# A change to a kernel

A Trainium2 kernel in raw Bass. Each change is traced through the code before it is run; then its result is given, and at the end why.

## The inputs

From the reference program:

~~~python
kernel_name = 'mk_adaln_attn_ffn_d1_seqx_r4_2db937'
~~~

The reference program's inputs, by name, type and shape:

~~~text
x: float32 [32, 64, 1024]
cond_128: float32 [32, 128]
fside_S_0: float32 [64]
L0_cond_W0: float32 [128, 128]
L0_cond_b0: float32 [128]
L0_cond_W1: float32 [128, 128]
L0_cond_b1: float32 [128]
L0_cond_W2: float32 [128, 8]
L0_cond_b2: float32 [8]
L0_cond_weight: float32 [8, 64, 64, 1]
L0_cond_bias_k: float32 [8, 64]
L0_attn_w_attn: float32 [3072, 1024]
L0_attn_w_proj: float32 [1024, 1024]
L0_attn_adapter_wte: float32 [10, 1024]
L0_attn_gating: float32 [1]
L0_cond2_weight: float32 [64, 16, 9]
L0_cond2_c_weight: float32 [64, 128]
L0_ffn_W_base: float32 [1024, 1024]
L0_ffn_b_base: float32 [1024]
L0_ffn_W_router: float32 [8, 1024]
L0_ffn_A: float32 [8, 16, 1024]
L0_ffn_B: float32 [8, 1024, 16]
~~~

## The kernel

This version passes the check below. Parts that the changes do not touch are left out, as marked.

~~~python
from contextlib import ExitStack
import numpy as np
import concourse.bass as bass
from concourse import mybir
F32 = mybir.dt.float32
F32R = mybir.dt.float32r
U32 = mybir.dt.uint32
ALU = mybir.AluOpType
ACT = mybir.ActivationFunctionType
AX = mybir.AxisListType.X
ds = bass.ds
P = 128
NB, NC, L = 32, 64, 1024
TOK = NB * NC
HD = 32
GH = P // HD
NG = L // P
UT = 512
# ... lines 19 to 21 left out
KC = L // P
NP = NB // 2
NA = 10
NE, RANK = 8, 16
NM = 8
# ... lines 27 to 29 left out
NF = L + NE * RANK + NE
# ... lines 31 to 34 left out
Q_, K_, V_ = 0, 1, 2
DMA_RING = 1024
def wait(eng, sem, value):
    if not isinstance(value, int) or value > 0:
# ... lines 39 to 46 stand in the diff
        def sem(name):
            return ctx.enter_context(nc.semaphore(name))
        condT = sb("m_condT", [P, NB])
        w0 = sb("m_w0", [P, P])
        w1 = sb("m_w1", [P, P])
        w2 = sb("m_w2", [P, NM])
# ... lines 53 to 70 stand in the diff
        soft_exp = sem("m_soft_exp")
        att_tr = sem("m_att_tr")
# ... lines 73 to 125 stand in the diff
                act.wait_ge(mlp_mm, n + 1)
# ... lines 127 to 147 stand in the diff
            dve.tensor_scalar(att[:], bank[0][0:NB, 128:128 + NM], stat[:, 0:1], None, ALU.subtract).then_inc(soft, 1)
            dve.wait_ge(soft_exp, 1)
            dve.reduce_sum(stat[:, 1:2], att[:], AX).then_inc(soft, 1)
            dve.wait_ge(soft, 3)
            dve.reciprocal(stat[:, 2:3], stat[:, 1:2]).then_inc(soft, 1)
# ... lines 153 to 179 stand in the diff
        wtehi_f = wtehi[:, :, :].bitcast(F32)
        cosT = sb("a_cos", [P, NC])
        sinT = sb("a_sin", [P, NC])
# ... lines 183 to 185 left out
        qr = sb("a_qr", [P, UT])
# ... lines 187 to 193 left out
        stat = sb("a_stat", [P, 2, 3, 8])
# ... lines 195 to 199 left out
        akbd = sb("a_akbd", [P, GH, NA])
        avbd = sb("a_avbd", [P, P])
        ysb = sb("a_ysb", [P, UT])
        bS, bPT, bY, bAD, bQ, bK, bV = bank[0:2], bank[2], bank[3], bank[4], bank[5], bank[6], bank[7]
# ... lines 204 to 214 stand in the diff
        rot_step = sem("a_rot_step")
        kbd_set = sem("a_kbd_set")
        vT_copied = sem("a_vT_copied")
# ... lines 218 to 247 left out
        NCONST, NCLEAR = 6, 7
        block = ctx.enter_context(nc.Block())
        def phases(eng, step, tail):
            step(0, 0)
            with eng.Fori(0, NG - 1) as g:
                for u in range(1, NU):
                    step(g, u)
                step(g + 1, 0)
            for u in range(1, NU):
                step(NG - 1, u)
            tail()
        def first(g, u):
            return isinstance(g, int) and g == 0 and u == 0
        def refill(g, u):
            return u == NU - 1 and not (isinstance(g, int) and g == NG - 1)
        @block.sync
        def _(sp):
# ... lines 265 to 278 stand in the diff
                    for x in (Q_, K_, V_):
                        sp.wait_ge(w_lo[x], g + 1)
                    sp.dma_start(wst[:], d["wqkvT"][ds(g + 1, 1)].rearrange("a p k x c -> p (a k) x c")
                                 ).then_inc(w_in, 16)
            def tail():
                store(NG - 1, NU - 1)
                sp.wait_ge(y_out, 16 * NG * NU)
            phases(sp, step, tail)
        @block.gpsimd
        def _(pool):
            for t in (kbd, vbd, aprob, avbd, akbd):
                pool.memset(t[:], 0.0).then_inc(cleared, 1)
            for t in (wtehi, wtelo):
# ... lines 292 to 299 stand in the diff
                wait(pe, aT_copied, m)
                wait(pe, pT_copied, 2 * m)
                for s in range(UP):
                    for b in range(2):
                        mm = pe.matmul(bS[s // 2][NC * b:NC * b + NC, (s % 2) * GH * NC:(s % 2 + 1) * GH * NC],
                                       qr[:, (2 * s + b) * NC:(2 * s + b + 1) * NC],
                                       kbd[:, 2 * s + b, :, :].rearrange("p h k -> p (h k)"), start=True, stop=True)
                    if s % 2:
                        mm.then_inc(scores, 1)
            def attend_ascores(m, groups):
# ... lines 310 to 317 stand in the diff
                for i in range(UP):
                    tr = pe.transpose(bS[0][:, i * P:(i + 1) * P], aprob[:, i, :, :].rearrange("p h a -> p (h a)"),
# ... lines 320 to 328 left out
            def attend_values(m, groups):
# ... lines 330 to 334 left out
                for s in range(UP):
                    if s % 2 == 0:
                        pe.wait_ge(pT_copied, 2 * m + s // 2 + 1)
                    for b in range(2):
                        for hp in range(2):
                            mm = pe.matmul(bY[2 * HD * hp:2 * HD * (hp + 1), (2 * s + b) * NC:(2 * s + b + 1) * NC],
# ... lines 341 to 343 left out
            def project(x, dst, g, u):
                pe.wait_ge(w_lo[x], g + 1)
                for c in range(KC):
                    for i, (w, z) in enumerate(split_passes(whi, wlo, zhi, zlo)):
                        mm = pe.matmul(dst[:], w[:, c, x, :], z[:, c, u * UT:(u + 1) * UT],
                                       start=(c == 0 and i == 0), stop=(c == KC - 1 and i == 2))
                mm.then_inc(mm_done[x], 1)
            def step(g, u):
# ... lines 352 to 357 left out
                wait(pe, turned[K_], n)
                project(K_, bK, g, u)
                wait(pe, turned[Q_], n)
                project(Q_, bQ, g, u)
                if att:
                    attend_transposes(n - 1)
# ... lines 364 to 369 stand in the diff
                            mm = pe.matmul(bAD[:, 0:2 * P], a[:, c, :], w[:, c, K_:V_ + 1, :].rearrange("p x c -> p (x c)"),
                                           start=(c == 0 and i == 0), stop=(c == KC - 1 and i == 2))
                    mm.then_inc(akv_mm, 1)
# ... lines 373 to 380 left out
                if u == 0:
                    pe.transpose(bAD[:, AKT:AKT + NA], akv[:, 0:P], ident[0:NA, 0:NA]).then_inc(ak_tr, 1)
# ... lines 383 to 390 left out
        def _(act):
# ... lines 392 to 394 left out
            def split_hi(x, g, n):
                act.wait_ge(w_in, 16 * g + 16)
                wait(act, mm_done[x], n)
                if x != Q_:
                    wait(act, akv_mm, g)
                act.activation(whi[:, :, x, :], wst[:, :, x, :], ACT.Copy).then_inc(w_hi[x], 1)
# ... lines 401 to 417 left out
            def step(g, u):
# ... lines 419 to 461 left out
                for b in range(2):
                    for h in range(2):
                        cp = act.activation(
                            vbd[NC * h:NC * (h + 1), :, b, :, HD * h:HD * (h + 1)],
                            bV[NC * b:NC * (b + 1), :].rearrange("p (s a h e) -> p s a h e", s=UP, a=2, h=2)[:, :, :, h, :],
                            ACT.Copy)
                cp.then_inc(vbd_set, 1)
            def tail():
                m = NG * NU - 1
# ... lines 471 to 478 stand in the diff
            dve.wait_ge(wte_hi, 1)
            dve.tensor_tensor(wtelo[:, :, 0:NA], wte[:], wtehi_f[:, :, 0:NA], ALU.subtract).then_inc(wte_lo, 1)
            def split_lo(x, g, n):
                dve.wait_ge(w_hi[x], g + 1)
                wait(dve, mm_done[x], n)
                if x != Q_:
                    wait(dve, akv_mm, g)
                dve.tensor_tensor(wlo[:, :, x, :], wst[:, :, x, :], whi_f[:, :, x, :], ALU.subtract
                                  ).then_inc(w_lo[x], 1)
# ... lines 488 to 504 left out
                def spread(t, k):
                    return stat[:, t, k, :].rearrange("p (a b) -> p a b", b=1).broadcast_to([P, 8, NC])
# ... lines 507 to 540 left out
            def step(g, u):
                n = NU * g + u
                if not first(g, u):
                    attend_softmax(n - 1)
                rotate(K_, bK, kr, n, ((kbd_set, n),), n)
                if refill(g, u):
                    split_lo(K_, g + 1, n + 1)
                rotate(Q_, bQ, qr, n, ((scores, 2 * n), (ascores, n)), n)
# ... lines 549 to 556 stand in the diff
        def sb(name, shape, dt=F32):
# ... lines 558 to 566 stand in the diff
        wflo = sb("f_wflo", [P, KC, NF], F32R)
        NST = 3
        loraB = sb("f_loraB", [P, L])
# ... lines 570 to 574 left out
        condT = sb("f_condT", [P, NB])
        cwT = sb("f_cwT", [P, NC])
        fside = sb("f_fside", [P, NC])
        ones = sb("f_ones", [P, P])
# ... lines 579 to 583 left out
        x1b = sb("f_x1b", [P, L])
        XW = PH + L + PH
        x4 = sb("f_x4", [P, 2, 2, XW])
        wst = [x4[:].rearrange("p b h t -> p (b h t)")[:, i * NF:(i + 1) * NF] for i in range(NST)]
# ... lines 588 to 590 left out
        osb = sb("f_osb", [P, L])
        lg = sb("f_lg", [P, NE])
        top = sb("f_top", [P, 8])
# ... lines 594 to 597 left out
        hwT = sb("f_hwT", [P, P])
        consts = sem("f_consts")
        cleared = sem("f_cleared")
        w_in = [sem(f"f_w_in{i}") for i in range(NST)]
        w_hi = sem("f_w_hi")
        w_lo = sem("f_w_lo")
        prods = sem("f_prods")
# ... lines 605 to 608 left out
        y_lo = sem("f_y_lo")
        x_in = sem("f_x_in")
        proj_mm = sem("f_proj_mm")
        x1_set = sem("f_x1_set")
# ... lines 613 to 619 left out
        route = sem("f_route")
        route_exp = sem("f_route_exp")
        hw_set = sem("f_hw_set")
# ... lines 623 to 625 left out
        out_set = sem("f_out_set")
        stored = sem("f_stored")
        NCONST = 8
        NX4 = 16
# ... lines 630 to 643 stand in the diff
                name, c, _, _, n = weights[i]
                wait(sp, w_lo, i - NST + 1)
                sp.dma_start(wst[i % NST][:, 0:n], d[name][c]).then_inc(w_in[i % NST], 16)
            def load_y(p):
                wait(sp, y_lo, p)
                sp.dma_start(yst[:], y_dram[ds(p, 1)].rearrange("a p k t -> p (a k) t")).then_inc(y_in, 16)
            def load_x(p):
                wait(sp, x1_set, p)
                sp.dma_start(xt[:], d["x"][ds(p * 2, 2)].rearrange("b c l -> (b c) l")).then_inc(x_in, 16)
            def spread(p):
                sp.wait_ge(x1_set, p + 1)
                wait(sp, conv_mm, 2 * p)
                if isinstance(p, int) and p == 0:
                    sp.wait_ge(w_lo, NW)
                for b in range(2):
                    for h in range(2):
                        for f in range(PH):
                            r = b * NC + h * HC
                            sp.dma_start(x4[HC * f:HC * (f + 1), b, h, PH - f:PH - f + L], x1[r:r + HC, :]
                                         ).then_inc(x4_in, 16)
            def store(p):
                sp.wait_ge(out_set, p + 1)
                sp.dma_start(out[ds(p * 2, 2)].rearrange("b c l -> (b c) l"), osb[:]).then_inc(stored, 16)
# ... lines 667 to 670 left out
            for dst, src in ((loraB, "loraB"), (toep, "toep"), (bbase, "bbase"), (ident, "ident"), (iota, "iota"),
                             (condT, "condT"), (cwT, "cwT"), (fside, "fside")):
                sp.dma_start(dst[:], d[src]).then_inc(consts, 16)
# ... lines 674 to 692 stand in the diff
            pool.wait_ge(w_lo, NW)
            pool.memset(x4[:, :, :, 0:1], 0.0).then_inc(cleared, 1)
            pool.memset(x4[:, :, :, PH + L:PH + L + 1], 0.0).then_inc(cleared, 1)
            pool.wait_ge(consts, 16 * NCONST)
            def add_bias(p):
# ... lines 698 to 704 stand in the diff
            pe.wait_ge(consts, 16 * NCONST)
# ... lines 706 to 724 stand in the diff
                for k in range(2):
                    for b in range(2):
                        for h in range(2):
                            for j in range(3):
                                t = PH * (P * k + j)
                                o = (2 * k + b) * 256 + h * P
# ... lines 731 to 770 stand in the diff
                act.wait_ge(y_in, 16 * (p + 1))
                wait(act, proj_mm, p)
                act.activation(yhi[:], yst[:], ACT.Copy).then_inc(y_hi, 1)
            def split_conv(p):
                act.wait_ge(conv_set, 2 * (p + 1))
                wait(act, ffn_mm, p)
                act.activation(chi[:], ct[:], ACT.Copy).then_inc(c_hi, 1)
            def route_and_copy(p):
                act.wait_ge(route, ROUTE_EXP + ROUTE_ALL * p)
                act.activation(rs[:, 1:2], rs[:, 0:1], ACT.Exp).then_inc(route_exp, 1)
                act.wait_ge(hw_tr, p + 1)
                wait(act, lora_mm, p)
                act.activation(hwT[:], bT[:, 0:P], ACT.Copy).then_inc(hwT_set, 1)
            for i, (_, c, hi, _, n) in enumerate(weights):
                act.wait_ge(w_in[i % NST], 16 * (i // NST + 1))
                act.activation(hi[:, c, :], wst[i % NST][:, 0:n], ACT.Copy).then_inc(w_hi, 1)
                if i == 0:
                    split_y(0)
# ... lines 789 to 800 stand in the diff
                dve.wait_ge(y_hi, p + 1)
                wait(dve, proj_mm, p)
                dve.tensor_tensor(ylo[:], yst[:], yhi[:].bitcast(F32), ALU.subtract).then_inc(y_lo, 1)
            def residual(p):
                dve.wait_ge(proj_mm, p + 1)
                dve.wait_ge(x_in, 16 * (p + 1))
                wait(dve, x1b_set, p)
                wait(dve, x4_in, 16 * NX4 * p)
                dve.tensor_tensor(x1[:], bP[:], xt[:], ALU.add).then_inc(x1_set, 1)
            def add_context(p):
                wait(dve, c_lo, p)
                for k in range(2):
                    dve.wait_ge(conv_mm, 2 * p + k + 1)
                    for b in range(2):
                        o = (2 * k + b) * 256
                        bias = ctxb[:, ds(p * P + b * NC, NC)].rearrange("p (h a o) -> p h a o", h=2, a=1)
                        for h in range(2):
                            op = dve.tensor_tensor(
                                ct[:, PH * k:PH * (k + 1), b * NC + h * HC:b * NC + (h + 1) * HC],
                                bC[:, o + h * P:o + (h + 1) * P].rearrange("p (q o) -> p q o", q=PH),
                                bias[:, h, :, :].broadcast_to([P, PH, HC]), ALU.add)
                    op.then_inc(conv_set, 1)
            def split_conv(p):
                dve.wait_ge(c_hi, p + 1)
                wait(dve, ffn_mm, p)
                dve.tensor_tensor(clo[:], ct[:], chi[:].bitcast(F32), ALU.subtract).then_inc(c_lo, 1)
            def router(p):
                base = ROUTE_ALL * p
                count = [0]
                def then(ins):
                    ins.then_inc(route, 1)
# ... lines 832 to 840 stand in the diff
                then(dve.max_index(topi[:], top[:], lg[:]))
                then(dve.tensor_copy(rs[:, 4:6], topi[:, 0:2]))
                dve.wait_ge(route_exp, p + 1)
                then(dve.tensor_scalar(rs[:, 2:3], rs[:, 1:2], 1.0, None, ALU.add))
# ... lines 845 to 847 left out
                for k in range(2):
                    then(dve.tensor_scalar(we[:, k, :], iota[:], rs[:, 4 + k:5 + k], rs[:, 6 + k:7 + k],
                                           ALU.is_equal, ALU.mult))
                then(dve.tensor_tensor(we[:, 2, :], we[:, 0, :], we[:, 1, :], ALU.add))
# ... lines 852 to 865 stand in the diff
                wait(dve, ctx_mm, i - 1)
                dve.tensor_tensor(cols, condT[:, 8 * i:8 * i + 8].rearrange("p (b a) -> p b a", a=1).broadcast_to([P, 8, NC]),
                                  cwT[:].rearrange("p (a o) -> p a o", a=1).broadcast_to([P, 8, NC]), ALU.mult
# ... lines 869 to 875 stand in the diff
                dve.wait_ge(w_hi, i + 1)
                dve.tensor_tensor(lo[:, c, :], wst[i % NST][:, 0:n], hi[:, c, :].bitcast(F32), ALU.subtract
                                  ).then_inc(w_lo, 1)
                if i == 0:
                    split_y(0)
            dve.wait_ge(ctx_set, TOK // 512)
# ... lines 882 to 901 stand in the diff
    with ExitStack() as ctx:
        with ExitStack() as front:
# ... lines 904 to 912 stand in the diff
    angle = np.outer(np.arange(NC, dtype=np.float32), theta).astype(np.float32)
    cos = np.cos(angle).astype(np.float32).T
    sin = np.sin(angle).astype(np.float32).T
    q, k = np.arange(P)[:, None] % NC, np.arange(NC)[None, :]
    return {
        "cos": np.tile(np.concatenate([cos, cos], 0), (GH, 1)),
        "sin": np.tile(np.concatenate([-sin, sin], 0), (GH, 1)),
        "mask": np.where(k <= q, 0.0, -1e30).astype(np.float32),
        "ident": np.eye(P, dtype=np.float32),
        "iota": np.tile(np.arange(NE, dtype=np.float32), (P, 1)),
    }
def layouts(v):
    w = v["L0_cond2_weight"]
    toep = np.zeros((P, 6, P), np.float32)
    for h in range(2):
        for j in range(3):
            for f in range(PH):
                for q in range(PH):
                    tap = PH * (j - 1) + f - q + TAPS // 2
                    if 0 <= tap < TAPS:
                        for gr in range(HC // CG):
                            o = h * HC + gr * CG
# ... lines 935 to 947 stand in the diff
        "wprojT": v["L0_attn_w_proj"].T.reshape(KC, P, L),
        "wffnT": last.T.reshape(2, P, PH, NF).transpose(0, 2, 1, 3).reshape(KC, P, NF),
        "loraB": v["L0_ffn_B"].transpose(0, 2, 1).reshape(NE * RANK, L),
# ... lines 951 to 968 left out
~~~

## The check

Each version is built for the chip and then run in the instruction-level simulator with its race detector on. The run must end, and the outputs must be finite and agree with the reference within bounds. A version can fail by a data race, a semaphore race, a deadlock, NaN or inf, wrong values, a read of memory that it has not written, or a refusal by the build. The simulator fills memory that was never written with NaN and refuses most reads of bytes that still belong to an earlier tile.

## Change 1, to the kernel above

~~~diff
--- before.py
+++ after.py
@@ -39,8 +39,11 @@
         eng.wait_ge(sem, value)
 def split_passes(hi_l, lo_l, hi_r, lo_r):
     return ((hi_l, hi_r), (hi_l, lo_r), (lo_l, hi_r))
-def mix_phase(nc, d, bank, zhi, zlo, zhi_f):
+def mix_phase(nc, d, bank, zhi, zlo, zhi_f, first_weights):
+    wst, whi, wlo, whi_f, w_in, w_hi, w_lo = first_weights
     NX = 4
+    NZ = 2
+    DC = 3
     with ExitStack() as ctx:
         def sb(name, shape, dt=F32):
             return ctx.enter_context(nc.sbuf_tensor(name, shape, dt))
@@ -53,18 +56,23 @@
         b0 = sb("m_b0", [P, 1])
         b1 = sb("m_b1", [P, 1])
         b2 = sb("m_b2", [1, NM])
-        ones = sb("m_ones", [1, NB])
+        biask = sb("m_biask", [NM, NC])
+        ones = sb("m_ones", [NM, P])
         ident = sb("m_ident", [NB, NB])
-        mixw = sb("m_mixw", [NM, NC, NC + 1])
+        mixw = sb("m_mixw", [P, NC // 2, NC])
         h0 = sb("m_h0", [P, NB])
         h1 = sb("m_h1", [P, NB])
         att = sb("m_att", [NB, NM])
         stat = sb("m_stat", [NB, 4])
-        attT = sb("m_attT", [NM, NB])
-        aggT = sb("m_aggT", [NC + 1, NB, NC])
-        xbuf = [sb(f"m_x{j}", [NC + 1, L]) for j in range(NX)]
+        attT = sb("m_attT", [P, NB])
+        prod = sb("m_prod", [NM, 2, 8, NC])
+        aggT = sb("m_aggT", [P, NP, 2, NC])
+        aggb = sb("m_aggb", [P, TOK])
+        xbuf = [sb(f"m_x{j}", [P, L]) for j in range(NX)]
+        zt = [sb(f"m_z{j}", [P, KC, P]) for j in range(NZ)]
         consts = sem("m_consts")
         ones_set = sem("m_ones_set")
+        cleared = sem("m_cleared")
         mlp_mm = sem("m_mlp_mm")
         mlp_act = sem("m_mlp_act")
         soft = sem("m_soft")
@@ -73,53 +81,78 @@
         att_copied = sem("m_att_copied")
         agg_mm = sem("m_agg_mm")
         agg_copied = sem("m_agg_copied")
+        prods = sem("m_prods")
+        aggb_mm = sem("m_aggb_mm")
+        aggb_copied = [sem(f"m_aggb_copied{k}") for k in range(2)]
         x_in = [sem(f"m_x_in{j}") for j in range(NX)]
         z_mm = [sem(f"m_z_mm{j}") for j in range(NX)]
+        z_sum = [sem(f"m_z_sum{j}") for j in range(NX)]
         z_hi = [sem(f"m_z_hi{j}") for j in range(NX)]
-        z_lo = [sem(f"m_z_lo{j}") for j in range(NX)]
-        NCONST = 9
+        z_lo_dve = [sem(f"m_z_lo_dve{j}") for j in range(NX)]
+        z_lo_pool = [sem(f"m_z_lo_pool{j}") for j in range(NX)]
+        NCONST = 11
+        agg_psum, aggb_psum = bank[4:6], (bank[6], bank[7])
         block = ctx.enter_context(nc.Block())
         @block.sync
         def _(sp):
-            for dst, src in ((condT, "condT"), (w0, "W0"), (w1, "W1"), (w2, "W2"), (b0, "b0"), (b1, "b1"),
-                             (b2, "b2"), (mixw, "mixw")):
+            for dst, src in ((condT, "condT"), (w0, "W0"), (b0, "b0"), (w1, "W1"), (b1, "b1"), (w2, "W2"),
+                             (b2, "b2"), (biask, "biask")):
                 sp.dma_start(dst[:], d[src]).then_inc(consts, 16)
+            for q in range(2):
+                sp.dma_start(mixw[64 * q:64 * q + NM, :, :], d["mixw"][:, 32 * q:32 * q + 32, :]).then_inc(consts, 16)
             sp.dma_start(ident[:], d["ident"][0:NB, 0:NB]).then_inc(consts, 16)
-            for j in range(NX):
-                sp.dma_start(xbuf[j][0:NC, :], d["x"][j]).then_inc(x_in[j], 16)
-            with sp.Fori(1, NB // NX) as it:
+            for j in range(2):
+                sp.dma_start(xbuf[j][:], d["x"][2 * j:2 * j + 2].rearrange("b c l -> (b c) l")).then_inc(x_in[j], 16)
+            sp.dma_start(wst[:], d["wqkvT"][0]).then_inc(w_in, 16)
+            for j in range(2, NX):
+                sp.dma_start(xbuf[j][:], d["x"][2 * j:2 * j + 2].rearrange("b c l -> (b c) l")).then_inc(x_in[j], 16)
+            with sp.Fori(1, NP // NX) as it:
                 for j in range(NX):
                     sp.wait_ge(z_mm[j], it)
-                    sp.dma_start(xbuf[j][0:NC, :], d["x"][ds(it * NX + j, 1)].rearrange("a c l -> (a c) l")
+                    sp.dma_start(xbuf[j][:], d["x"][ds((it * NX + j) * 2, 2)].rearrange("b c l -> (b c) l")
                                  ).then_inc(x_in[j], 16)
         @block.tensor
         def _(pe):
             pe.wait_ge(consts, 16 * NCONST)
-            pe.wait_ge(ones_set, 1 + NX)
+            pe.wait_ge(ones_set, 1)
             pe.matmul(bank[0][:, 0:NB], w0[:], condT[:], start=True, stop=True).then_inc(mlp_mm, 1)
             pe.wait_ge(mlp_act, 1)
             pe.matmul(bank[0][:, 64:64 + NB], w1[:], h0[:], start=True, stop=True).then_inc(mlp_mm, 1)
             pe.wait_ge(mlp_act, 2)
             pe.matmul(bank[0][0:NB, 128:128 + NM], h1[:], w2[:], start=True, stop=False)
-            pe.matmul(bank[0][0:NB, 128:128 + NM], ones[:], b2[:], start=False, stop=True).then_inc(mlp_mm, 1)
+            pe.matmul(bank[0][0:NB, 128:128 + NM], ones[0:1, 0:NB], b2[:], start=False, stop=True).then_inc(mlp_mm, 1)
             pe.wait_ge(soft, 5)
             pe.transpose(bank[1][0:NM, 0:NB], att[:], ident[:]).then_inc(att_tr, 1)
-            pe.wait_ge(att_copied, 1)
+            pe.wait_ge(att_copied, 2)
             for o in range(NC):
-                mm = pe.matmul(bank[4 + o // 16][0:NC + 1, (o % 16) * NB:(o % 16 + 1) * NB], mixw[:, o, :], attT[:],
-                               start=True, stop=True)
-                if o % 16 == 15:
+                cols = slice((o % 32) * NP, (o % 32 + 1) * NP)
+                for b in range(2):
+                    mm = pe.matmul(agg_psum[o // 32][NC * b:NC * (b + 1), cols], mixw[64 * (o // 32):64 * (o // 32) + NM, o % 32, :],
+                                   attT[64 * (o // 32):64 * (o // 32) + NM, b:NB:2],
+                                   start=True, stop=True)
+                if o % 32 == 31:
                     mm.then_inc(agg_mm, 1)
+            for i in range(TOK // 512):
+                pe.wait_ge(prods, i + 1)
+                wait(pe, aggb_copied[i % 2], i // 2)
+                pe.matmul(aggb_psum[i % 2][:], ones[:], prod[:, i % 2, :, :].rearrange("p b o -> p (b o)"),
+                          start=True, stop=True).then_inc(aggb_mm, 1)
             pe.wait_ge(agg_copied, 4)
-            with pe.Fori(0, NB // NX) as it:
+            for k in range(2):
+                pe.wait_ge(aggb_copied[k], 2)
+            with pe.Fori(0, NP // NX) as it:
                 for j in range(NX):
                     pe.wait_ge(x_in[j], 16 * it + 16)
-                    pe.wait_ge(z_lo[j], it)
+                    pe.wait_ge(z_sum[j], it)
                     for c in range(KC):
-                        mm = pe.matmul(bank[j][:, c * NC:(c + 1) * NC], xbuf[j][:, c * P:(c + 1) * P],
-                                       aggT[:, ds(it * NX + j, 1), :].rearrange("p a o -> p (a o)"),
+                        mm = pe.matmul(bank[2 * j + c // 4][:, (c % 4) * P:(c % 4 + 1) * P],
+                                       xbuf[j][:, c * P:(c + 1) * P],
+                                       aggT[:, ds(it * NX + j, 1), :, :].rearrange("p a b o -> p (a b o)"),
                                        start=True, stop=True)
                     mm.then_inc(z_mm[j], 1)
+        def agg_copy(copy, q, b):
+            return copy(aggT[NC * b:NC * (b + 1), :, b, 32 * q:32 * q + 32].rearrange("p b o -> p o b"),
+                        agg_psum[q][NC * b:NC * (b + 1), :].rearrange("p (o b) -> p o b", b=NP))
         @block.scalar
         def _(act):
             for n, (h, b) in enumerate(((h0, b0), (h1, b1))):
@@ -127,21 +160,33 @@
                 act.activation(h[:], bank[0][:, 64 * n:64 * n + NB], ACT.Gelu, bias=b[:, 0:1]).then_inc(mlp_act, 1)
             act.wait_ge(soft, 2)
             act.activation(att[:], att[:], ACT.Exp).then_inc(soft_exp, 1)
-            for q in range(0, 4, 2):
-                act.wait_ge(agg_mm, q + 1)
-                act.activation(aggT[:, :, 16 * q:16 * q + 16].rearrange("p b o -> p o b"),
-                               bank[4 + q][0:NC + 1, :].rearrange("p (o b) -> p o b", b=NB), ACT.Copy
-                               ).then_inc(agg_copied, 1)
-            with act.Fori(0, NB // NX) as it:
+            act.wait_ge(agg_mm, 1)
+            act.wait_ge(cleared, 1)
+            for b in range(2):
+                agg_copy(lambda o, i: act.activation(o, i, ACT.Copy), 0, b).then_inc(agg_copied, 1)
+            for i in range(1, TOK // 512, 2):
+                act.wait_ge(aggb_mm, i + 1)
+                act.activation(aggb[:, 512 * i:512 * (i + 1)], aggb_psum[1][:], ACT.Copy).then_inc(aggb_copied[1], 1)
+            for x in (K_, Q_, V_):
+                act.wait_ge(w_in, 16)
+                act.activation(whi[:, :, x, :], wst[:, :, x, :], ACT.Copy).then_inc(w_hi[x], 1)
+            with act.Fori(0, NP // NX) as it:
                 for j in range(NX):
-                    act.wait_ge(z_mm[j], it + 1)
-                    act.activation(zhi[:, :, ds((it * NX + j) * NC, NC)],
-                                   bank[j][:, :].rearrange("p (c t) -> p c t", t=NC), ACT.Copy).then_inc(z_hi[j], 1)
+                    act.wait_ge(z_sum[j], it + 1)
+                    act.activation(zhi[:, :, ds((it * NX + j) * P, P)], zt[j % NZ][:], ACT.Copy).then_inc(z_hi[j], 1)
+        def z_lo(eng, it, j, c0, c1):
+            cols = ds((it * NX + j) * P, P)
+            return eng.tensor_tensor(zlo[:, c0:c1, cols], zt[j % NZ][:, c0:c1, :], zhi_f[:, c0:c1, cols], ALU.subtract)
+        @block.gpsimd
+        def _(pool):
+            pool.memset(aggT[:], 0.0).then_inc(cleared, 1)
+            with pool.Fori(0, NP // NX) as it:
+                for j in range(NX):
+                    pool.wait_ge(z_hi[j], it + 1)
+                    z_lo(pool, it, j, DC, KC).then_inc(z_lo_pool[j], 1)
         @block.vector
         def _(dve):
             dve.memset(ones[:], 1.0).then_inc(ones_set, 1)
-            for j in range(NX):
-                dve.memset(xbuf[j][NC:NC + 1, :], 1.0).then_inc(ones_set, 1)
             dve.wait_ge(mlp_mm, 3)
             dve.reduce_max(stat[:, 0:1], bank[0][0:NB, 128:128 + NM], AX).then_inc(soft, 1)
             dve.wait_ge(soft, 1)
@@ -153,27 +198,54 @@
             dve.wait_ge(soft, 4)
             dve.tensor_scalar(att[:], att[:], stat[:, 2:3], None, ALU.mult).then_inc(soft, 1)
             dve.wait_ge(att_tr, 1)
-            dve.tensor_copy(attT[:], bank[1][0:NM, 0:NB]).then_inc(att_copied, 1)
-            for q in range(1, 4, 2):
-                dve.wait_ge(agg_mm, q + 1)
-                dve.tensor_copy(aggT[:, :, 16 * q:16 * q + 16].rearrange("p b o -> p o b"),
-                                bank[4 + q][0:NC + 1, :].rearrange("p (o b) -> p o b", b=NB)).then_inc(agg_copied, 1)
-            with dve.Fori(0, NB // NX) as it:
+            for q in range(2):
+                dve.tensor_copy(attT[64 * q:64 * q + NM, :], bank[1][0:NM, 0:NB]).then_inc(att_copied, 1)
+            dve.wait_ge(att_copied, 2)
+            for i in range(TOK // 512):
+                if i == 2:
+                    dve.wait_ge(agg_mm, 2)
+                    dve.wait_ge(cleared, 1)
+                    for b in range(2):
+                        agg_copy(dve.tensor_copy, 1, b).then_inc(agg_copied, 1)
+                wait(dve, aggb_mm, i - 1)
+                dve.tensor_tensor(prod[:, i % 2, :, :],
+                                  attT[0:NM, 8 * i:8 * i + 8].rearrange("p (b a) -> p b a", a=1).broadcast_to([NM, 8, NC]),
+                                  biask[:].rearrange("p (a o) -> p a o", a=1).broadcast_to([NM, 8, NC]), ALU.mult
+                                  ).then_inc(prods, 1)
+                if i % 2 == 0:
+                    dve.wait_ge(aggb_mm, i + 1)
+                    dve.tensor_copy(aggb[:, 512 * i:512 * (i + 1)], aggb_psum[0][:]).then_inc(aggb_copied[0], 1)
+            for k in range(2):
+                dve.wait_ge(aggb_copied[k], 2)
+            for x in (K_, Q_, V_):
+                dve.wait_ge(w_hi[x], 1)
+                dve.tensor_tensor(wlo[:, :, x, :], wst[:, :, x, :], whi_f[:, :, x, :], ALU.subtract
+                                  ).then_inc(w_lo[x], 1)
+            with dve.Fori(0, NP // NX) as it:
                 for j in range(NX):
-                    dve.wait_ge(z_hi[j], it + 1)
-                    cols = ds((it * NX + j) * NC, NC)
-                    dve.tensor_tensor(zlo[:, :, cols], bank[j][:, :].rearrange("p (c t) -> p c t", t=NC),
-                                      zhi_f[:, :, cols], ALU.subtract).then_inc(z_lo[j], 1)
-def attention_phase(nc, d, bank, zhi, zlo, y_dram):
+                    dve.wait_ge(z_mm[j], it + 1)
+                    k, turn = (j - NZ, it + 1) if j >= NZ else (j - NZ + NX, it)
+                    dve.wait_ge(z_lo_pool[k], turn)
+                    dve.wait_ge(z_lo_dve[k], turn)
+                    for half in range(2):
+                        z = dve.tensor_tensor(
+                            zt[j % NZ][:, 4 * half:4 * half + 4, :],
+                            bank[2 * j + half][:].rearrange("p (c t) -> p c t", t=P),
+                            aggb[:, ds((it * NX + j) * P, P)].rearrange("p (a t) -> p a t", a=1).broadcast_to([P, 4, P]),
+                            ALU.add)
+                    z.then_inc(z_sum[j], 1)
+                    if j >= 1:
+                        dve.wait_ge(z_hi[j - 1], it + 1)
+                        z_lo(dve, it, j - 1, 0, DC).then_inc(z_lo_dve[j - 1], 1)
+                dve.wait_ge(z_hi[NX - 1], it + 1)
+                z_lo(dve, it, NX - 1, 0, DC).then_inc(z_lo_dve[NX - 1], 1)
+def attention_phase(nc, d, bank, zhi, zlo, y_dram, weights):
+    wst, whi, wlo, whi_f, w_in, w_hi, w_lo = weights
     with ExitStack() as ctx:
         def sb(name, shape, dt=F32):
             return ctx.enter_context(nc.sbuf_tensor(name, shape, dt))
         def sem(name):
             return ctx.enter_context(nc.semaphore(name))
-        wst = sb("a_wst", [P, KC, 3, P])
-        whi = sb("a_whi", [P, KC, 3, P], F32R)
-        wlo = sb("a_wlo", [P, KC, 3, P], F32R)
-        whi_f = whi[:, :, :, :].bitcast(F32)
         wte = sb("a_wte", [P, KC, NA])
         wtehi = sb("a_wtehi", [P, KC, P], F32R)
         wtelo = sb("a_wtelo", [P, KC, P], F32R)
@@ -204,11 +276,8 @@
         AKT = 2 * P
         consts = sem("a_consts")
         cleared = sem("a_cleared")
-        w_in = sem("a_w_in")
         wte_hi = sem("a_wte_hi")
         wte_lo = sem("a_wte_lo")
-        w_hi = {Q_: sem("a_wq_hi"), K_: sem("a_wk_hi"), V_: sem("a_wv_hi")}
-        w_lo = {Q_: sem("a_wq_lo"), K_: sem("a_wk_lo"), V_: sem("a_wv_lo")}
         mm_done = {Q_: sem("a_q_mm"), K_: sem("a_k_mm"), V_: sem("a_v_mm")}
         turned = {Q_: sem("a_q_turned"), K_: sem("a_k_turned")}
         rotated = {Q_: sem("a_q_rotated"), K_: sem("a_k_rotated")}
@@ -265,14 +334,11 @@
             for dst, src in ((wte, "wteT"), (cosT, "cos"), (sinT, "sin"), (mask, "mask"), (ident, "ident"),
                              (gate, "gate")):
                 sp.dma_start(dst[:], d[src]).then_inc(consts, 16)
-            sp.dma_start(wst[:], d["wqkvT"][0]).then_inc(w_in, 16)
             def store(g, u):
                 sp.wait_ge(y_copied, NU * g + u + 1)
                 sp.dma_start(y_dram[u * UP:(u + 1) * UP, :, ds(g, 1), :].rearrange("i p a t -> p i (a t)"),
                              ysb[:].rearrange("p (i t) -> p i t", i=UP)).then_inc(y_out, 16)
             def step(g, u):
-                if u == 0 and not (isinstance(g, int) and g == NG - 1):
-                    pass
                 if not first(g, u):
                     store(*((g, u - 1) if u else (g - 1, NU - 1)))
                 if u == 1 and not (isinstance(g, int) and g == NG - 1):
@@ -292,8 +358,6 @@
                 pool.memset(t[:].bitcast(F32), 0.0).then_inc(cleared, 1)
         @block.tensor
         def _(pe):
-            pe.wait_ge(consts, 16 * NCONST)
-            pe.wait_ge(wte_lo, 1)
             def attend_scores(m):
                 pe.wait_ge(rotated[Q_], m + 1)
                 pe.wait_ge(kbd_set, m + 1)
@@ -310,8 +374,10 @@
                 wait(pe, ashifted, m)
                 pe.wait_ge(akbd_set, groups)
                 for i in range(UP):
-                    mm = pe.matmul(bAD[:, i * GH * NA:(i + 1) * GH * NA], qr[:, i * P:(i + 1) * P],
-                                   akbd[:].rearrange("p h a -> p (h a)"), start=True, stop=True)
+                    for b in range(2):
+                        mm = pe.matmul(bAD[NC * b:NC * (b + 1), i * GH * NA:(i + 1) * GH * NA],
+                                       qr[:, (2 * i + b) * NC:(2 * i + b + 1) * NC],
+                                       akbd[:].rearrange("p h a -> p (h a)"), start=True, stop=True)
                 mm.then_inc(ascores, 1)
             def attend_transposes(m):
                 pe.wait_ge(aprobs, m + 1)
@@ -364,6 +430,7 @@
                 wait(pe, vbd_set, n)
                 project(V_, bV, g, u)
                 if u == 0:
+                    pe.wait_ge(wte_lo, 1)
                     wait(pe, ashifted, n)
                     for c in range(KC):
                         for i, (a, w) in enumerate(split_passes(wtehi, wtelo, whi, wlo)):
@@ -471,8 +538,6 @@
                 attend_exp(m)
                 attend_copies(m)
                 y_copy(m)
-            for x in (K_, Q_, V_):
-                split_hi(x, 0, 0)
             phases(act, step, tail)
         @block.vector
         def _(dve):
@@ -549,8 +614,6 @@
                 if refill(g, u):
                     split_lo(Q_, g + 1, n + 1)
                     split_lo(V_, g + 1, n + 1)
-            for x in (K_, Q_, V_):
-                split_lo(x, 0, 0)
             phases(dve, step, lambda: attend_softmax(NG * NU - 1))
 def ffn_phase(nc, d, bank2, y_dram, out):
     with ExitStack() as ctx:
@@ -558,9 +621,10 @@
             return ctx.enter_context(nc.sbuf_tensor(name, shape, dt))
         def sem(name):
             return ctx.enter_context(nc.semaphore(name))
-        bP, bF, bC, bMisc = bank2
-        bR = bMisc[:, 0:512]
-        bT = bMisc[:, 512:1024]
+        bP, bF, bC, bT = bank2
+        CW = 388
+        cuts = [(512 * i, CW * i, min(CW * (i + 1), NF)) for i in range(3)]
+        HID = 512 * 2 + L - 2 * CW
         wphi = sb("f_wphi", [P, KC, L], F32R)
         wplo = sb("f_wplo", [P, KC, L], F32R)
         wfhi = sb("f_wfhi", [P, KC, NF], F32R)
@@ -630,14 +694,12 @@
         weights = [("wprojT", c, wphi, wplo, L) for c in range(KC)] + [("wffnT", c, wfhi, wflo, NF) for c in range(KC)]
         NW = len(weights)
         block = ctx.enter_context(nc.Block())
-        def phases(eng, head, step, last):
+        def phases(eng, head, step):
             head()
             with eng.Fori(0, NP - 2) as p:
-                step(p)
-            step(NP - 2)
-            last()
-        def more(p):
-            return not isinstance(p, int) or p < NP - 2
+                step(p, True, True)
+            step(NP - 2, False, True)
+            step(NP - 1, False, False)
         @block.sync
         def _(sp):
             def load_w(i):
@@ -674,19 +736,19 @@
             for i in range(NST, NW):
                 load_w(i)
             def head():
+                load_y(1)
                 spread(0)
                 load_x(1)
-                load_y(1)
-            def step(p):
-                spread(p + 1)
-                if more(p):
+                spread(1)
+            def step(p, two_ahead, one_ahead):
+                if two_ahead:
+                    load_y(p + 2)
                     load_x(p + 2)
-                    load_y(p + 2)
                 store(p)
-            def last():
-                store(NP - 1)
-                sp.wait_ge(stored, 16 * NP)
-            phases(sp, head, step, last)
+                if two_ahead:
+                    spread(p + 2)
+            phases(sp, head, step)
+            sp.wait_ge(stored, 16 * NP)
         @block.gpsimd
         def _(pool):
             pool.memset(ones[:], 1.0).then_inc(cleared, 1)
@@ -698,7 +760,10 @@
                 pool.wait_ge(x1_set, p + 1)
                 wait(pool, out_set, p)
                 pool.tensor_tensor(x1b[:], x1[:], bbase[:], ALU.add).then_inc(x1b_set, 1)
-            phases(pool, lambda: add_bias(0), lambda p: add_bias(p + 1), lambda: None)
+            def step(p, two_ahead, one_ahead):
+                if one_ahead:
+                    add_bias(p + 1)
+            phases(pool, lambda: add_bias(0), step)
         @block.tensor
         def _(pe):
             pe.wait_ge(cleared, 1)
@@ -706,19 +771,21 @@
             for i in range(TOK // 512):
                 pe.wait_ge(prods, i + 1)
                 wait(pe, ctx_set, i - 1)
-                pe.matmul(bMisc[:, (i % 2) * 512:(i % 2 + 1) * 512], ones[:], osb[:, (i % 2) * 512:(i % 2 + 1) * 512],
+                pe.matmul(bC[:, (i % 2) * 512:(i % 2 + 1) * 512], ones[:], osb[:, (i % 2) * 512:(i % 2 + 1) * 512],
                           start=True, stop=True).then_inc(ctx_mm, 1)
-            def project(p, head=False):
-                pe.wait_ge(y_lo, p + 1)
-                wait(pe, x1_set, p)
-                for c in range(KC):
+            def project(p, c0, c1, head=False):
+                if c0 == 0:
+                    pe.wait_ge(y_lo, p + 1)
+                    wait(pe, x1_set, p)
+                for c in range(c0, c1):
                     if head:
                         pe.wait_ge(w_lo, c + 1)
                     for i, (y, w) in enumerate(split_passes(yhi, ylo, wphi, wplo)):
                         for n in range(2):
                             mm = pe.matmul(bP[:, n * 512:(n + 1) * 512], y[:, c, :], w[:, c, n * 512:(n + 1) * 512],
                                            start=(c == 0 and i == 0), stop=(c == KC - 1 and i == 2))
-                mm.then_inc(proj_mm, 1)
+                if c1 == KC:
+                    mm.then_inc(proj_mm, 1)
             def convolve(p):
                 pe.wait_ge(x4_in, 16 * NX4 * (p + 1))
                 wait(pe, conv_set, 2 * p)
@@ -731,40 +798,41 @@
                                 mm = pe.matmul(bC[:, o:o + P], x4[:, b, h, t:t + PH * (P - 1) + 1:PH],
                                                toep[:, 3 * h + j, :], start=(j == 0), stop=(j == 2))
                     mm.then_inc(conv_mm, 1)
-            def last_layer(p, head=False):
+            def last_layer(p):
                 pe.wait_ge(c_lo, p + 1)
                 wait(pe, out_set, p)
-                wait(pe, hw_set, p)
                 for c in range(KC):
                     for i, (a, w) in enumerate(split_passes(chi, clo, wfhi, wflo)):
-                        for dst, n0, n1 in ((bF[:, 0:512], 0, 512), (bF[:, 512:1024], 512, 1024),
-                                            (bR[:, 0:NF - L], L, NF)):
-                            mm = pe.matmul(dst, a[:, c, :], w[:, c, n0:n1], start=(c == 0 and i == 0),
-                                           stop=(c == KC - 1 and i == 2))
+                        for at, n0, n1 in cuts:
+                            mm = pe.matmul(bF[:, at:at + n1 - n0], a[:, c, :], w[:, c, n0:n1],
+                                           start=(c == 0 and i == 0), stop=(c == KC - 1 and i == 2))
                 mm.then_inc(ffn_mm, 1)
             def low_rank(p):
                 pe.wait_ge(hw_set, p + 1)
                 wait(pe, hwT_set, p)
                 pe.transpose(bT[:, 0:P], hw[:], ident[:]).then_inc(hw_tr, 1)
                 pe.wait_ge(hwT_set, p + 1)
-                for n in range(2):
-                    mm = pe.matmul(bF[:, n * 512:(n + 1) * 512], hwT[:], loraB[:, n * 512:(n + 1) * 512],
+                for at, n0, n1 in cuts:
+                    n1 = min(n1, L)
+                    mm = pe.matmul(bF[:, at:at + n1 - n0], hwT[:], loraB[:, n0:n1],
                                    start=False, stop=True, skip_group_check=True)
                 mm.then_inc(lora_mm, 1)
             def head():
-                project(0, head=True)
+                project(0, 0, KC, head=True)
+                project(1, 0, KC)
                 pe.wait_ge(cleared, 3)
                 convolve(0)
                 pe.wait_ge(w_lo, NW)
-            def step(p):
-                project(p + 1)
+            def step(p, two_ahead, one_ahead):
                 last_layer(p)
-                convolve(p + 1)
+                if two_ahead:
+                    project(p + 2, 0, KC // 2)
                 low_rank(p)
-            def last():
-                last_layer(NP - 1)
-                low_rank(NP - 1)
-            phases(pe, head, step, last)
+                if one_ahead:
+                    convolve(p + 1)
+                if two_ahead:
+                    project(p + 2, KC // 2, KC)
+            phases(pe, head, step)
         @block.scalar
         def _(act):
             def split_y(p):
@@ -789,12 +857,13 @@
             def head():
                 split_y(1)
                 split_conv(0)
-            def step(p):
-                if more(p):
+            def step(p, two_ahead, one_ahead):
+                if two_ahead:
                     split_y(p + 2)
                 route_and_copy(p)
-                split_conv(p + 1)
-            phases(act, head, step, lambda: route_and_copy(NP - 1))
+                if one_ahead:
+                    split_conv(p + 1)
+            phases(act, head, step)
         @block.vector
         def _(dve):
             def split_y(p):
@@ -832,9 +901,9 @@
                     count[0] += 1
                     dve.wait_ge(route, base + count[0])
                 dve.wait_ge(ffn_mm, p + 1)
-                dve.tensor_copy(lg[:], bR[:, P:P + NE]).then_inc(route, 1)
+                dve.tensor_copy(lg[:], bF[:, HID + P:HID + P + NE]).then_inc(route, 1)
                 count[0] += 1
-                then(dve.max(top[:], bR[:, P:P + NE]))
+                then(dve.max(top[:], bF[:, HID + P:HID + P + NE]))
                 dve.tensor_tensor(rs[:, 0:1], top[:, 1:2], top[:, 0:1], ALU.subtract).then_inc(route, 1)
                 count[0] += 1
                 assert count[0] == ROUTE_EXP
@@ -852,14 +921,17 @@
                 assert count[0] == ROUTE_ALL
                 wait(dve, hw_tr, p)
                 dve.tensor_tensor(hw[:].rearrange("p (e r) -> p e r", r=RANK),
-                                  bR[:, 0:P].rearrange("p (e r) -> p e r", r=RANK),
+                                  bF[:, HID:HID + P].rearrange("p (e r) -> p e r", r=RANK),
                                   we[:, 2, :].rearrange("p (e a) -> p e a", a=1).broadcast_to([P, NE, RANK]),
                                   ALU.mult).then_inc(hw_set, 1)
             def finish(p):
                 dve.wait_ge(lora_mm, p + 1)
                 dve.wait_ge(x1b_set, p + 1)
                 wait(dve, stored, 16 * p)
-                dve.tensor_tensor(osb[:], bF[:], x1b[:], ALU.add).then_inc(out_set, 1)
+                dve.tensor_tensor(osb[:, 0:2 * CW].rearrange("p (a c) -> p a c", a=2),
+                                  bF[:, 0:1024].rearrange("p (a c) -> p a c", a=2)[:, :, 0:CW],
+                                  x1b[:, 0:2 * CW].rearrange("p (a c) -> p a c", a=2), ALU.add)
+                dve.tensor_tensor(osb[:, 2 * CW:L], bF[:, 1024:HID], x1b[:, 2 * CW:L], ALU.add).then_inc(out_set, 1)
             dve.wait_ge(consts, 16 * NCONST)
             for i in range(TOK // 512):
                 cols = osb[:, (i % 2) * 512:(i % 2 + 1) * 512].rearrange("p (b o) -> p b o", o=NC)
@@ -869,7 +941,7 @@
                                   ).then_inc(prods, 1)
                 dve.wait_ge(ctx_mm, i + 1)
                 dve.tensor_tensor(ctxb[:, 512 * i:512 * (i + 1)].rearrange("p (b o) -> p b o", o=NC),
-                                  bMisc[:, (i % 2) * 512:(i % 2 + 1) * 512].rearrange("p (b o) -> p b o", o=NC),
+                                  bC[:, (i % 2) * 512:(i % 2 + 1) * 512].rearrange("p (b o) -> p b o", o=NC),
                                   fside[:].rearrange("p (a o) -> p a o", a=1).broadcast_to([P, 8, NC]), ALU.add
                                   ).then_inc(ctx_set, 1)
             for i, (_, c, hi, lo, n) in enumerate(weights):
@@ -882,20 +954,20 @@
             def head():
                 residual(0)
                 split_y(1)
+                residual(1)
                 add_context(0)
                 split_conv(0)
-            def step(p):
-                residual(p + 1)
-                if more(p):
+            def step(p, two_ahead, one_ahead):
+                if two_ahead:
                     split_y(p + 2)
                 router(p)
-                add_context(p + 1)
                 finish(p)
-                split_conv(p + 1)
-            def last():
-                router(NP - 1)
-                finish(NP - 1)
-            phases(dve, head, step, last)
+                if one_ahead:
+                    add_context(p + 1)
+                    split_conv(p + 1)
+                if two_ahead:
+                    residual(p + 2)
+            phases(dve, head, step)
 ROUTE_EXP, ROUTE_ALL = 3, 12
 def build(nc, d, out):
     y_dram = nc.dram_tensor("y_scratch", (NP, P, NG, P), F32).ap()
@@ -904,9 +976,16 @@
             bank = [front.enter_context(nc.psum_tensor(f"bank{i}", [P, 512], F32)) for i in range(8)]
             zhi = front.enter_context(nc.sbuf_tensor("z_hi", [P, KC, TOK], F32R))
             zlo = front.enter_context(nc.sbuf_tensor("z_lo", [P, KC, TOK], F32R))
-            mix_phase(nc, d, bank, zhi, zlo, zhi[:, :, :].bitcast(F32))
-            attention_phase(nc, d, bank, zhi, zlo, y_dram)
-        bank2 = [ctx.enter_context(nc.psum_tensor(f"wide{i}", [P, 1024], F32)) for i in range(4)]
+            wst = front.enter_context(nc.sbuf_tensor("w_st", [P, KC, 3, P], F32))
+            whi = front.enter_context(nc.sbuf_tensor("w_hi", [P, KC, 3, P], F32R))
+            wlo = front.enter_context(nc.sbuf_tensor("w_lo", [P, KC, 3, P], F32R))
+            w_in = front.enter_context(nc.semaphore("w_in"))
+            w_his = {x: front.enter_context(nc.semaphore(f"w_hi_set{x}")) for x in (Q_, K_, V_)}
+            w_los = {x: front.enter_context(nc.semaphore(f"w_lo_set{x}")) for x in (Q_, K_, V_)}
+            weights = (wst, whi, wlo, whi[:, :, :, :].bitcast(F32), w_in, w_his, w_los)
+            mix_phase(nc, d, bank, zhi, zlo, zhi[:, :, :].bitcast(F32), weights)
+            attention_phase(nc, d, bank, zhi, zlo, y_dram, weights)
+        bank2 = [ctx.enter_context(nc.psum_tensor(f"wide{i}", [P, 512 * n], F32)) for i, n in enumerate((2, 3, 2, 1))]
         ffn_phase(nc, d, bank2, y_dram, out)
 def constants():
     theta = (1.0 / 10000.0 ** (np.arange(0, HD, 2, dtype=np.float32) / HD)).astype(np.float32)
@@ -935,13 +1014,12 @@
                             toep[f * HC + gr * CG:f * HC + (gr + 1) * CG, 3 * h + j,
                                  q * HC + gr * CG:q * HC + (gr + 1) * CG] = w[o:o + CG, :, tap].T
     last = np.concatenate([v["L0_ffn_W_base"], v["L0_ffn_A"].reshape(NE * RANK, L), v["L0_ffn_W_router"]], 0)
-    mixw = np.concatenate([v["L0_cond_weight"][..., 0], v["L0_cond_bias_k"][:, :, None]], 2)
     return {
         "x": v["x"],
         "condT": v["cond_128"].T,
         "W0": v["L0_cond_W0"], "W1": v["L0_cond_W1"], "W2": v["L0_cond_W2"],
         "b0": v["L0_cond_b0"][:, None], "b1": v["L0_cond_b1"][:, None], "b2": v["L0_cond_b2"][None],
-        "mixw": mixw,
+        "mixw": v["L0_cond_weight"][..., 0], "biask": v["L0_cond_bias_k"],
         "wqkvT": v["L0_attn_w_attn"].reshape(3, NG, P, KC, P).transpose(1, 4, 3, 0, 2),
         "wteT": v["L0_attn_adapter_wte"].reshape(NA, KC, P).transpose(2, 1, 0),
         "gate": np.broadcast_to(v["L0_attn_gating"], (P, 1)),
~~~

### Trace

1. Diff inventory.
- Mix signature, constants and buffers: `biask`, `ones [NM,P]`, `mixw [P,32,64]`, `attT [P,NB]`, `prod`, `aggT [P,16,2,64]`, `aggb [P,2048]`, four `xbuf [P,L]`, two `zt`.
- Mix semaphores: `cleared`, `prods`, `aggb_mm`, `aggb_copied[2]`, `z_sum`, `z_lo_dve`, `z_lo_pool`; NCONST becomes 11.
- Mix streams: pairs of batches, banks 4-5 for agg, 6-7 for the bias, 2j and 2j+1 for z; Pool takes chunks 3-7 of zlo; the first weight split moves here.
- Attention: weights come from outside, PE loses its head waits and gains `pe.wait_ge(wte_lo, 1)`, `ascores` is split by half.
- FFN: PSUM widths 2,3,2,1, `cuts`, `HID`, a new step order two ahead, a two-part `finish`.
- build/layouts: front tensors, `mixw` without the bias column, `biask`.

2. Constants. SP issues 8 loads, 2 for `mixw` and 1 for `ident`: 11, equal to NCONST. `ones_set` gets one increment and PE waits for 1. `ones[0:1, 0:NB]` is [1,32] against `b2` [1,8]: legal.

3. Agg matmuls. For o=0, `mixw[0:8,0,:]` is [8,64] and `attT[0:8,b:NB:2]` is [8,16]; the output is 64 partitions at 64b, columns 0-15. For o=31 the columns are 496-511; for o=32 the row start is 64, in bank 5. Are rows 64-71 written? `mixw` by DMA q=1, `attT` by the second copy, and PE waits `att_copied` 2. The two row tiles use different banks, so the row-tile rule in the Trainium skill's PSUM page is not touched.

4. Agg copies. Source [64,32,16] from (o b), destination `aggT[64b.., :, b, 32q..]` turned to (o, pair): the shapes match. Off-diagonal blocks come from Pool's memset; ACT and DVE both wait `cleared` 1. `agg_copied` receives 2+2 = 4. Partition 64b+c matches `"b c l -> (b c) l"`, so K=128 gives the right sum for each half.

5. Bias loop, four trips. DVE i=0: prod[0], waits `aggb_mm` 1, copies. i=1: prod[1]. i=2: waits `agg_mm` 2 and `cleared`, copies, then `aggb_mm` 1 before reusing prod[0]. i=3: `aggb_mm` 2 before prod[1]. PE i=2 waits `aggb_copied[0]` 1, given at i=0; i=3 waits `aggb_copied[1]` 1, from ACT after its bank 4 copies. ACT needs only `agg_mm` 1 and Pool's memset. No cycle. The final counts are 2 and 2, as waited. DVE's read of its own `attT` is guarded by `att_copied` 2.

6. Do z matmuls overwrite banks still being read? Banks 4-7 are covered by `agg_copied` 4 and `aggb_copied[k]` 2; bank 1 by `att_copied` 2; bank 0 readers precede `soft` 5. In the loop, `pe.wait_ge(z_sum[j], it)` follows DVE's reads of both banks of j. The increment sits on the second half; VectorE is a strict FIFO, so the first half is read earlier.

7. zt slots. it=0: j=0 has k=2, turn 0; j=1 has k=3, turn 0; j=2 has k=0, turn 1; j=3 has k=1, turn 1. DVE's own lo for 0 is issued in trip j=1, for 1 in j=2. At it=1, j=1 waits lo of 3 with turn 1, issued at the end of it=0. Pool waits only `z_hi`, ACT only `z_sum`. ACT's read of zt ends before `z_hi`, which both lo parts awaited. The slot is safe and nothing circles. Chunks 0-2 plus 3-7 cover KC=8. Pool reads and writes SBUF only.

8. xbuf: the load at `it` waits `z_mm[j] >= it`; PE waits 16*it+16. Pair it*4+j reaches 15, x rows 30-31. Good.

9. Weights. `w_in` 16, `w_hi[x]` 1, `w_lo[x]` 1 are made in mix and persist; attention's refill for g+1=1 waits 32, then w_hi 2, and projection at g=0 waits `w_lo` 1. The counts continue where the removed calls left them.

10. Does PE in attention touch `ident` or `wtehi` before they arrive? Trip (0,0) projects K, Q and V from whi/zhi, then `pe.wait_ge(wte_lo, 1)` stands before akv and its transpose. `wte_lo` follows `wte_hi`, whose ACT wait for consts is in left-out lines. Before the change DVE began with the same wte_hi wait before using cos, so the chain must carry consts there. Later transposes come after this wait.

11. Split `ascores`: 64 columns of qr at (2i+b)*64 land on partitions 64b. Same values, different quadrants, same K rows.

12. Space in mix. zhi and zlo 131072; w tensors 36864; mixw, aggT, aggb, zt 32768; xbuf 16384; prod 4096; small ones about 2556. Total 223740 bytes. With 229376 per partition and a `DMA_RING` of 1024, 228352 remain. Is the ring really that small? The FFN phase of the passing code already needs more than 208 KiB (wide weights 139776, x4 over 16 KiB, twelve or so 4 KiB tiles, `ctxb` 8 KiB), so the 16 KiB reserve is not in force. About 4.5 KiB is left.

13. FFN PSUM: 2+3+2+1 = 8 banks. cuts are (0,0,388), (512,388,776), (1024,776,1160). HID = 1024+1024-776 = 1272; the router's last column is 1408 = 1024+384. Low rank ends its third cut at L, width 248, columns 1024-1271, clear of the hidden part. With start=False it adds onto bits set by `last_layer`; nothing else clears bF in between. `finish` takes 2×388 and 248 = 1024 columns.

14. Was the dropped `wait(pe, hw_set, p)` needed? `out_set` p comes from `finish(p-1)`, after the hw write on DVE's queue and after lora. Covered.

15. bC holds the context product first. `convolve(0)` waits `x4_in` 256, which needs `x1_set` 1, after DVE's `ctx_set` 4 wait. Covered.

16. FFN head. SP: load_y(1) waits y_lo 1; spread(0); load_x(1); spread(1) waits x1_set 2 and conv_mm 2. DVE: residual(1) needs proj_mm 2, x_in 32, x1b_set 1, x4_in 256. PE does project(1) before convolve(0), needing y_lo 2 and x1_set 1. All are given without spread(1). No cycle.

17. Step p=0: DVE split_y(2) needs y_hi 3, thus y_in 48 and proj_mm 2; load_y(2) needs y_lo 2, done. PE: last_layer(0), half of project(2) (y_lo 3, x1_set 2), low_rank(0), convolve(1) (x4_in 512, conv_set 2), other half. Only bF, bT and bC are written between the halves, so bP's partial sum stays. DVE residual(2) needs x1b_set 2, from Pool after out_set 1, and x4_in 512. spread(2) needs x1_set 3 and conv_mm 4. Every term is supplied.

18. Middle p=7: residual(9) waits x4_in 256*9 (spread(8), issued at p=6) and x1b_set 9. Last p=13 does project, residual and spread of 15; step 14 does bias, convolution and context of 15; step 15 only finishes. store(15), then stored 256.

19. Could `osb` be overwritten early? `finish(p)` waits stored 16*p before both parts; the increment is on the second.

20. Weighing: no step left a fault. The riskiest new access is the reuse of `zt` by three engines, closed by `dve.wait_ge(z_lo_pool[k], turn)` with `z_lo_dve[k]`; next is the PE's missing consts wait, closed by `pe.wait_ge(wte_lo, 1)`. Remaining doubts are the SBUF margin and Pool's F32R output, on which the Trainium skill does not say. The forecast is a pass.

Verdict before the run: it passes the check (chance of passing: 84 in 100).

### Result

The version passed the check.

## Why change 1 passed

A near version failed with a semaphore race:

~~~text
SemaphoreRace: PE (I-119) waits for semaphore $108 m_cleared >= 2, which can be met by Pool (I-424) (incremented it to 1), DVE (I-492) (incremented it to 2) and also by DVE (I-492) (incremented it to 2), DVE (I-493) (incremented it to 3): on hardware the wait may pass after either.
~~~

From that version to this one:

~~~diff
--- before.py
+++ after.py
@@ -72,4 +72,5 @@
         zt = [sb(f"m_z{j}", [P, KC, P]) for j in range(NZ)]
         consts = sem("m_consts")
+        ones_set = sem("m_ones_set")
         cleared = sem("m_cleared")
         mlp_mm = sem("m_mlp_mm")
@@ -83,5 +84,5 @@
         prods = sem("m_prods")
         aggb_mm = sem("m_aggb_mm")
-        aggb_copied = sem("m_aggb_copied")
+        aggb_copied = [sem(f"m_aggb_copied{k}") for k in range(2)]
         x_in = [sem(f"m_x_in{j}") for j in range(NX)]
         z_mm = [sem(f"m_z_mm{j}") for j in range(NX)]
@@ -114,5 +115,5 @@
         def _(pe):
             pe.wait_ge(consts, 16 * NCONST)
-            pe.wait_ge(cleared, 2)
+            pe.wait_ge(ones_set, 1)
             pe.matmul(bank[0][:, 0:NB], w0[:], condT[:], start=True, stop=True).then_inc(mlp_mm, 1)
             pe.wait_ge(mlp_act, 1)
@@ -134,9 +135,10 @@
             for i in range(TOK // 512):
                 pe.wait_ge(prods, i + 1)
-                wait(pe, aggb_copied, i - 1)
+                wait(pe, aggb_copied[i % 2], i // 2)
                 pe.matmul(aggb_psum[i % 2][:], ones[:], prod[:, i % 2, :, :].rearrange("p b o -> p (b o)"),
                           start=True, stop=True).then_inc(aggb_mm, 1)
             pe.wait_ge(agg_copied, 4)
-            pe.wait_ge(aggb_copied, 4)
+            for k in range(2):
+                pe.wait_ge(aggb_copied[k], 2)
             with pe.Fori(0, NP // NX) as it:
                 for j in range(NX):
@@ -160,10 +162,10 @@
             act.activation(att[:], att[:], ACT.Exp).then_inc(soft_exp, 1)
             act.wait_ge(agg_mm, 1)
-            act.wait_ge(cleared, 3)
+            act.wait_ge(cleared, 1)
             for b in range(2):
                 agg_copy(lambda o, i: act.activation(o, i, ACT.Copy), 0, b).then_inc(agg_copied, 1)
             for i in range(1, TOK // 512, 2):
                 act.wait_ge(aggb_mm, i + 1)
-                act.activation(aggb[:, 512 * i:512 * (i + 1)], aggb_psum[1][:], ACT.Copy).then_inc(aggb_copied, 1)
+                act.activation(aggb[:, 512 * i:512 * (i + 1)], aggb_psum[1][:], ACT.Copy).then_inc(aggb_copied[1], 1)
             for x in (K_, Q_, V_):
                 act.wait_ge(w_in, 16)
@@ -185,8 +187,6 @@
         @block.vector
         def _(dve):
-            dve.memset(ones[:], 1.0).then_inc(cleared, 1)
-            dve.memset(stat[:], 0.0).then_inc(cleared, 1)
+            dve.memset(ones[:], 1.0).then_inc(ones_set, 1)
             dve.wait_ge(mlp_mm, 3)
-            dve.wait_ge(cleared, 3)
             dve.reduce_max(stat[:, 0:1], bank[0][0:NB, 128:128 + NM], AX).then_inc(soft, 1)
             dve.wait_ge(soft, 1)
@@ -205,4 +205,5 @@
                 if i == 2:
                     dve.wait_ge(agg_mm, 2)
+                    dve.wait_ge(cleared, 1)
                     for b in range(2):
                         agg_copy(dve.tensor_copy, 1, b).then_inc(agg_copied, 1)
@@ -214,6 +215,7 @@
                 if i % 2 == 0:
                     dve.wait_ge(aggb_mm, i + 1)
-                    dve.tensor_copy(aggb[:, 512 * i:512 * (i + 1)], aggb_psum[0][:]).then_inc(aggb_copied, 1)
-            dve.wait_ge(aggb_copied, TOK // 512)
+                    dve.tensor_copy(aggb[:, 512 * i:512 * (i + 1)], aggb_psum[0][:]).then_inc(aggb_copied[0], 1)
+            for k in range(2):
+                dve.wait_ge(aggb_copied[k], 2)
             for x in (K_, Q_, V_):
                 dve.wait_ge(w_hi[x], 1)
~~~

The easiest place to break was the mix phase's start-up, where Pool, DVE and ACT all announce work that PE or another engine awaits. In the near version Pool's `aggT` memset and DVE's two memsets all incremented `cleared`. The message names the result: PE's wait for `m_cleared >= 2` can be met by Pool (I-424) then DVE (I-492), or by DVE (I-492) and DVE (I-493). The rule, where every increment is 1 as here, is that an increment which a wait did not count must be ordered after the wait or after the increments that the wait counted.

Here `dve.memset(ones[:], 1.0).then_inc(ones_set, 1)` has its own semaphore. Only Pool increments `cleared`, and ACT and DVE both wait for 1.

The same split was made for `aggb_copied`. With one counter, PE's i = 3 wait for 2 could be met by DVE's copies for i = 0 and i = 2 while ACT still reads bank 7 for i = 1 (not run). `wait(pe, aggb_copied[i % 2], i // 2)` ties each wait to the engine that reads that bank.

`agg_copied` is still shared by ACT and DVE, but `pe.wait_ge(agg_copied, 4)` needs all four increments, so only one set can meet it.

On a chip. No chip run of this version is shown, and a pass in the simulator leaves that open.

The trace in hindsight. Step 5 comes nearest: it matches each `aggb_copied[k]` count to its copy. No step asks whether different engines' increments could meet one wait, so the near version's fault was passed by.

Step 5 is false in "ACT needs only `agg_mm` 1 and Pool's memset": its first bias copy also needs `aggb_mm` 2. There is still no cycle, since PE's i = 1 matmul waits only for `prods` 2.

Step 12 is false in "about 2556" and "Total 223740 bytes": the small tensors give 2552 and the unpadded total is 223736.

Step 13 is false in "the router's last column is 1408": the router's columns are 1400-1407, and 1408 is the exclusive end of the slice. It still lies within the third bank, so nothing else changes.

Step 12's view of the reserve rested on a guess about left-out tiles, and step 10's consts chain on left-out lines. The pass settles the space and build doubt, Pool's F32R output included, and the consts order for the simulator.

To carry over. When a change makes several engines increment one semaphore, list for each wait every set of increments that can reach its value. Where every increment is 1, as in the message, a wait below the full total needs a semaphore per engine unless each increment that it does not count is ordered after the wait or after the increments that it counts, while a wait for the full total has only one set.
